# A change to a kernel

A Trainium2 kernel in raw Bass. Each change is traced through the code before it is run; then its result is given, and at the end why.

## The inputs

The reference program's inputs, by name, type and shape:

~~~text
x: float32 [8, 256, 128]
ctx_1024: float32 [8, 512, 128]
L0_attn_Wq: float32 [128, 128]
L0_attn_bq: float32 [128]
L0_attn_Wk: float32 [128, 128]
L0_attn_bk: float32 [128]
L0_attn_Wv: float32 [128, 128]
L0_attn_bv: float32 [128]
L0_attn_Wo: float32 [128, 128]
L0_attn_bo: float32 [128]
L0_xattn_Wq: float32 [128, 128]
L0_xattn_bq: float32 [128]
L0_xattn_Wk: float32 [128, 128]
L0_xattn_bk: float32 [128]
L0_xattn_Wv: float32 [128, 128]
L0_xattn_bv: float32 [128]
L0_xattn_Wo: float32 [128, 128]
L0_xattn_bo: float32 [128]
L0_ffn_router_w: float32 [8, 128]
L0_ffn_gate_w: float32 [8, 352, 128]
L0_ffn_up_w: float32 [8, 352, 128]
L0_ffn_down_w: float32 [8, 128, 352]
~~~

## The kernel

This version passes the check below. Parts that the changes do not touch are left out, as marked.

~~~python
# ... lines 1 to 3 stand in the diff
F32 = mybir.dt.float32
F32R = mybir.dt.float32r
BF16 = mybir.dt.bfloat16
I32 = mybir.dt.int32
U32 = mybir.dt.uint32
ALU = mybir.AluOpType
ACT = mybir.ActivationFunctionType
AX = mybir.AxisListType
P = 128
LN_EPS = 1e-5
H, E = 16, 8
G, J = 4, 4
NP = 3
PIECES_OF_ROWS = ((0, 0), (1, 0), (2, 0), (0, 1), (1, 1), (2, 1), (0, 2), (1, 2))
U = H // 2
SCALE = 1.0 / float(E) ** 0.5
CEILING = 30.0
CH = 16
END = ("y2", "x2T", "lg", "ct")
PROJ = ("q2", "k2", "v2", "nq", "nk")
SELF = ("qk1", "v1", "s1", "p1T", "y1", "x1T")
TURN = ("T0", "T1", "aT")
SLOTS = {0: (("q2", "Y"), ("k2", "X")), 1: (("qk1", "Y"), ("T0", "X"), ("T1", "Y")), 2: (("aT", "X"), ("worst", "Y")),
# ... lines 27 to 34 stand in the diff
def parts(i, B):
    return ((END if 1 <= i <= B else ()) + (PROJ if 0 <= i + 1 < B else ()) + (SELF if 0 <= i + 2 < B else ())
            + (TURN if i == B else ()) + (("worst",) if i == B else ())
# ... lines 38 to 50 stand in the diff
        return
    eng.compute_val(count)
    eng.wait_ge(w["sem"], w["n"])
    eng.wait_ge(sem, count)
def routing_buffers(sb, QT, NE):
    r = {n: sb(n, [P, QT, NE]) for n in ("rank", "position", "mine")}
    r["chosen"] = sb("chosen", [P, QT, NE], BF16)
    r.update({n: sb(n, [P, QT]) for n in ("top", "first", "slot_f")})
# ... lines 59 to 61 left out
    QT, NE = r["rank"].shape[1:]
    link(V.tensor_reduce(r["top"][:], logits, AX.X, ALU.max))
    for n in range(QT):
        last = V.scalar_tensor_tensor(r["rank"][:, n], logits[:, n], r["top"][:, n:n + 1], route["rank"], ALU.is_equal, ALU.mult)
    link(last)
    link(V.tensor_reduce(r["first"][:], r["rank"][:], AX.X, ALU.max))
    return V.tensor_tensor(r["chosen"][:], r["rank"][:], r["first"][:].unsqueeze(2).broadcast_to([P, QT, NE]), ALU.is_equal)
def count_chosen(mm, bank, r, w):
    NE = r["rank"].shape[2]
    first, second = r["chosen"][:, 0], r["chosen"][:, 1]
# ... lines 72 to 78 left out
    QT, NE = r["rank"].shape[1:]
# ... lines 80 to 110 left out
    link(V.tensor_tensor(r["before"][:], r["tiles"][:], r["ends"][:], ALU.subtract))
# ... lines 112 to 117 left out
def fill_up(eng, w, experts_, tiles, filled_up):
    NE, NT = w["list"]["over"].shape[1:]
    for e in experts_:
        start = e * (NT + 1) * P
        row = eng.value_load(w["list"]["next_slot"][0:1, e:e + 1], min_val=start, max_val=start + (NT + 1 - tiles) * P)
        eng.dma_start(w["slots"][bass.ds(row, tiles * P)].rearrange("(n p) c -> p n c", p=P),
                      w["empty"][:].unsqueeze(1).broadcast_to([P, tiles, w["empty"].shape[1]])).then_inc(filled_up, 16)
ROUTE_LINKS = 7
def attention(nc, ctx, w, io):
    B, S, D = io["x"].shape
# ... lines 128 to 143 stand in the diff
    v1 = sb("v1", [P, QT, D])
    negmax1 = sb("negmax1", [P, QT])
    shift1 = sb("shift1", [P, QT])
    p1 = sb("p1", [P, QT, S])
    sum1 = sb("sum1", [P, QT])
    rsum1 = sb("rsum1", [P, QT])
    p1T = sb("p1T", [P, QT, S])
    bv_cols = sb("bv_cols", [P, P])
    wvo = sb("wvo", [P, 2, D])
# ... lines 153 to 155 left out
    ve1 = sb("ve1", [P, QT])
    rstd1 = sb("rstd1", [P, QT])
    x1 = sb("x1", [P, QT, D])
    ctxb = sb("ctxb", [P, SC])
    qsplit = sb("qsplit", [P, NP, S], BF16)
    ksplit = sb("ksplit", [P, NP, SC], BF16)
    qrest = sb("qrest", [P, S])
    krest = sb("krest", [P, SC])
    sq = sb("sq", [P, S], BF16)
    sk = sb("sk", [P, SC], BF16)
    kst = sb("kst", [P, 2, U, SC], BF16)
    qst = sb("qst", [P, 2, 2, U, S], BF16)
    vaug = sb("vaug", [P, 2, KT, H, 32])
# ... lines 169 to 174 left out
    att_rows = sb("att_rows", [P, QT, E, H])
# ... lines 176 to 182 left out
    x2T = sb("x2T", [P, S])
    half = sb("half", [P, QT])
# ... lines 185 to 187 left out
    qd = nc.dram_tensor("q_parts", [NP, P, S], BF16).ap()
    step_of_numbers = sb("step_of_numbers", [P, QT, 4], I32)
    od = nc.dram_tensor("outputs_and_sums", [P, G, S], F32).ap()
    psS = ctx.enter_context(nc.psum_tensor("psS", [P, 2, J * S], F32))
# ... lines 192 to 200 stand in the diff
    tokens_ready, routed, chosen_ready, slots_ready = (
        sem(n) for n in ("tokens_ready", "routed", "chosen_ready", "slots_ready"))
    next_ready, listed, filled_up = sem("next_slots_ready"), sem("listed"), sem("filled_up")
    half_set, rden_rows_ready = sem("half_set"), sem("rden_rows_ready")
    negmax_ready, shift_ready, rsum_ready = sem("negmax_ready"), sem("shift_ready"), sem("rsum_ready")
    t1_ready, st1_ready, mv1_ready, ve1_ready, x1_ready = (
        sem(n) for n in ("t1_ready", "st1_ready", "mv1_ready", "ve1_ready", "x1_ready"))
    t2_ready, st2_ready, mv2_ready, ve2_ready, x2_ready = (
# ... lines 209 to 215 stand in the diff
    prod = sb("norm_products", [P, B])
    worst = sb("worst", [P, 1])
    worst_all = sb("worst_all", [1, 1])
    sq_ready, sk_ready = sem("sq_ready"), sem("sk_ready")
    heads_ready, vaug_cleared = sem("heads_ready"), sem("vaug_cleared")
    qd_in, kst_in, qst_in, qst_cleared = (sem(n) for n in ("qd_in", "kst_in", "qst_in", "qst_cleared"))
    ROWS = len(PIECES_OF_ROWS)
# ... lines 223 to 245 stand in the diff
                load_rows(i + 3)
            if i == B:
                sp.wait_ge(next_ready, 1)
                fill_up(sp, w, range(NE // 2), QT + 1, filled_up)
            if "attended" in steps:
                sp.wait_ge(o_taken, 2 * i)
# ... lines 252 to 261 stand in the diff
                    sp.wait_ge(aT_ready, i - 1)
# ... lines 263 to 293 stand in the diff
        def mm_whole(out_, l, r, start=True, stop=True, **k):
# ... lines 295 to 302 left out
        def step(name, i, p):
# ... lines 304 to 329 stand in the diff
                for kt in range(QT):
                    for n in range(QT):
# ... lines 332 to 338 stand in the diff
            elif name == "x1T":
                pe.wait_ge(x1_ready, i + 3)
# ... lines 341 to 347 stand in the diff
                last = mm(bank[:], w["wk2"][:], ctxb[:])
            elif name == "v2":
                for n in range(KT):
                    last = mm(bank[:, n * D:(n + 1) * D], ctxb[:, n * P:(n + 1) * P], w["wv2"][:])
            elif name == "nq":
                if i == -1:
                    pe.wait_ge(heads_ready, 1)
                pe.wait_ge(sq_ready, i + 2)
                last = mm(bank[:, 0:S], w["heads"][:], sq[:])
            elif name == "nk":
                pe.wait_ge(sk_ready, i + 2)
# ... lines 359 to 367 left out
            elif name == "ct":
                pe.wait_ge(chosen_ready, i)
                last = count_chosen(mm, bank, r, w)
            elif name in ("T0", "T1"):
                n = int(name == "T1")
                pe.wait_ge(o_taken, 2 * i)
# ... lines 374 to 390 stand in the diff
                pe.wait_ge(kst_in, KST_IN * (i + 1))
                pe.wait_ge(qst_in, QST_IN * (i + 1))
            if c >= 2 or i > 0:
                pe.wait_ge(probs_ready, CH * i + c - 1)
            for jj in range(J // 2):
                u = J // 2 * g + jj
                for n in range(P // 32):
                    last = mm_whole(psS[32 * n:32 * n + 32, c % 2, jj * 2 * S:(jj + 1) * 2 * S],
                              kst[:, p, u, kt * P + 32 * n:kt * P + 32 * n + 32], qst[:, p, :, u, :], tile_position=(0, 32 * n))
            last.then_inc(scores_done, 1)
# ... lines 401 to 409 left out
        def one(i, p, steps):
            cross = 0 <= i < B
            for c in range(CH):
                if cross and c + 1 < CH:
                    scores(i, p, c + 1)
                if cross and c == CH - 1 and "k2" in steps:
                    scores(i + 1, 1 - p, 0)
                for name, _ in SLOTS.get(c, ()):
                    if name in steps:
# ... lines 419 to 431 stand in the diff
                if cross:
                    act.wait_ge(scores_done, CH * i + c + 1)
                    if c >= NP2 or i > 0:
                        act.wait_ge(pv_done, CH * i + c + 1 - NP2)
# ... lines 436 to 460 stand in the diff
        fill_up(act, w, range(NE // 2, NE), QT + 1, filled_up)
    @block.vector
# ... lines 463 to 477 stand in the diff
                last = V.bn_stats(st[:, n, :], src[:, n, :])
            last.then_inc(st_ready, 1)
            wait_apart(dve, w, st_ready, count)
# ... lines 481 to 483 left out
            dve.wait_ge(mv_ready, count)
            V.tensor_scalar(ve[:], mv[:, :, 1], LN_EPS, None, ALU.add).then_inc(ve_ready, 1)
        def outputs(half, count):
            dve.wait_ge(pv_done, count)
            V.tensor_copy(oS[:, 2 * half:2 * half + 2], psO[:, 2 * half:2 * half + 2]).then_inc(o_taken, 1)
        def step(name, i, p):
            if name == "k2":
                if i >= 0:
                    dve.wait_ge(kst_in, KST_IN * (i + 1))
                    dve.wait_ge(sk_ready, i + 1)
                split("k2", i, ksplit, krest, SC, w["bcol"][:, 3:4], khigh_ready)
            elif name == "q2":
                if i >= 0:
                    dve.wait_ge(qd_in, QD_IN * (i + 1))
                    dve.wait_ge(sq_ready, i + 1)
                split("q2", i, qsplit, qrest, S, w["bcol"][:, 2:3], qhigh_ready)
            elif name == "v2":
# ... lines 501 to 518 stand in the diff
                bank = read(name, i)
                V.tensor_reduce(negmax1[:], bank[:].rearrange("p (t k) -> p t k", t=QT), AX.X, ALU.max,
                                negate=True).then_inc(negmax_ready, 1)
# ... lines 522 to 536 stand in the diff
                dve.wait_ge(rsum_ready, i + 3)
                for n in range(QT):
                    last = V.scalar_tensor_tensor(t1[:, n, :], bank[:, n * D:(n + 1) * D], rsum1[:, n:n + 1], xb[:, n, :],
# ... lines 540 to 546 stand in the diff
                n = int(name == "T1")
# ... lines 548 to 564 stand in the diff
                links = [0 if name == "lg" else 3]
                def link(ins):
                    links[0] += 1
                    ins.then_inc(routed, 1)
                    dve.wait_ge(routed, ROUTE_LINKS * (i - 1) + links[0])
# ... lines 570 to 581 stand in the diff
            elif name == "attended":
# ... lines 583 to 585 left out
                V.tensor_tensor(aT[:], oT[:, 0], rden[:], ALU.mult).then_inc(aT_ready, 1)
            elif name == "x1":
                dve.wait_ge(rstd1_ready, i + 3)
                if i > -2:
                    dve.wait_ge(x1b_ready, i + 2)
                for n in range(QT):
                    last = V.tensor_scalar(x1[:, n, :], t1[:, n, :], mv1[:, n, 0:1], rstd1[:, n:n + 1], ALU.subtract, ALU.mult)
                last.then_inc(x1_ready, 1)
# ... lines 594 to 604 left out
            elif name == "outputs1":
                outputs(1, CH * i)
                if i == B:
                    V.tensor_tensor(prod[:], w["qnorm"][:], w["knorm"][:], ALU.mult).then_inc(norms_ready, 1)
# ... lines 609 to 615 stand in the diff
            for name in DVE_ORDER:
                if name in steps:
                    step(name, i, p)
        dve.wait_ge(w["sem"], w["n"])
        dve.wait_ge(w["first_in"], 16 * len(w["first_loads"]))
        V.tensor_scalar(bv_cols[:], w["route_consts"]["ones"], w["bcol"][:, 4:5], None, ALU.mult).then_inc(bv_ready, 1)
        V.tensor_copy(w["heads"][:], w["same_head"]).then_inc(heads_ready, 1)
# ... lines 623 to 628 stand in the diff
            steps[0] += 1
            ins.then_inc(listed, 1)
            dve.wait_ge(listed, steps[0])
        list_tiles(V, link, w)
# ... lines 633 to 661 stand in the diff
            if "y2" in steps:
# ... lines 663 to 672 stand in the diff
            pool.wait_ge(x2_ready, i)
            for n in range(QT):
                Q.indirect_dma_start(out=w["slots"], out_offset=bass.IndirectOffsetOnAxis(ap=r["slot"][:, n:n + 1], axis=0),
                                     in_=x2s[:, n, :], in_offset=None).then_inc(w["scattered"], 16)
        def x1b_of(b):
            return w["x1b"][:, bass.ds(b, 1)].rearrange("p b t d -> p (b t) d")
        Q.memset(half[:], -0.5).then_inc(half_set, 1)
        Q.memset(qst[:].rearrange("p b h u s -> p (b h u s)").bitcast(F32), 0.0).then_inc(qst_cleared, 1)
        Q.memset(vaug[:, :, :, :, 2 * E:32], 0.0).then_inc(vaug_cleared, 1)
        Q.memset(vaug[:, :, :, :, E:2 * E], 1.0).then_inc(vaug_cleared, 1)
        Q.memset(w["empty"][:, 0:D], 0.0).then_inc(w["empty_ready"], 1)
        Q.iota(w["empty"][:, D:D + 4].bitcast(I32), [[0, 4]], base=B * S, channel_multiplier=1).then_inc(w["empty_ready"], 1)
        numbers = x2s[:, :, D:D + 4].bitcast(I32)
# ... lines 686 to 691 stand in the diff
def exact_attention(nc, ctx, w, io):
    B, S, D = io["x"].shape
    SC = io["ctxT"].shape[1] // B
    QT, KT = S // P, SC // P
    CHUNKS, MAXIMA = G * KT, H * QT
    def sb(name, shape, dt=F32):
        return ctx.enter_context(nc.sbuf_tensor(name, shape, dt))
    def sem(name):
        return w["whole"].enter_context(nc.semaphore("e_" + name))
    ctxb = sb("e_ctxb", [P, SC])
    qsplit = sb("e_qsplit", [P, 2, S], F32R)
    ksplit = sb("e_ksplit", [P, 2, SC], F32R)
    kst = sb("e_kst", [P, G, SC], F32R)
    qst = sb("e_qst", [P, G, J, S], F32R)
    vaug = sb("e_vaug", [P, KT, H, 32])
# ... lines 707 to 723 left out
    x2T = sb("e_x2T", [P, S])
    half = sb("e_half", [P, QT])
    qd = nc.dram_tensor("e_q_parts", [2, P, S], F32).ap()
# ... lines 727 to 729 left out
    psO = ctx.enter_context(nc.psum_tensor("e_psO", [P, G, S], F32))
    psX = ctx.enter_context(nc.psum_tensor("e_psX", [P, 512], F32))
    psY = ctx.enter_context(nc.psum_tensor("e_psY", [P, 512], F32))
    vaug_cleared, start = sem("vaug_cleared"), sem("batch_may_start")
    names = ("q2", "k2", "v2", "mT", "T0", "T1", "aT", "y2", "x2T", "lg", "ct")
    done = {n: sem(n + "_done") for n in names}
    took = {n: sem(n + "_taken") for n in names}
    ctx_in, kd_in, qd_in, md_in = sem("ctx_in"), sem("k_parts_out"), sem("q_parts_out"), sem("m_parts_out")
    kst_in, qst_in, mst_in = sem("kst_in"), sem("qst_in"), sem("m_rows_in")
    max_done, max_taken, scores_done, probs_ready, pv_done = (
        sem(n) for n in ("max_scores_done", "maximum_taken", "scores_done", "probs_ready", "pv_done"))
    o_taken, ve2_ready, rstd2_ready, x2_ready, step_done = (
        sem(n) for n in ("o_taken", "ve2_ready", "rstd2_ready", "x2_ready", "dve_step_done"))
# ... lines 743 to 747 left out
    def for_batches(eng, one, prepare=lambda: None, finish=lambda: None):
        eng.wait_ge(w["decided"], 1)
        flag = eng.value_load(w["unbounded"][0:1, 0:1], min_val=0, max_val=1)
        with eng.If(flag > 0):
            eng.drain().then_inc(entered, 1)
            eng.wait_ge(entered, ENGINES)
            prepare()
            with eng.Fori(0, B) as b:
                eng.wait_ge(start, b + CLEARED)
                one(b)
            eng.wait_ge(start, B + CLEARED)
            finish()
            eng.drain().then_inc(left, 1)
# ... lines 761 to 765 left out
    def _(sp):
# ... lines 767 to 793 left out
        for_batches(sp, one, finish=finish)
    @block.tensor
    def _(pe):
        def mm(out_, l, r, start_=True, stop=True, **k):
            return nc.tensor.matmul(out_, l, r, start=start_, stop=stop, **k)
# ... lines 799 to 858 left out
    def _(act):
# ... lines 860 to 867 left out
    def _(dve):
        V = nc.vector
# ... lines 870 to 874 left out
        def one(b):
# ... lines 876 to 880 left out
            def read(name, bank):
                dve.wait_ge(done[name], b + 1)
                return bank
# ... lines 884 to 890 left out
            V.tensor_tensor(vaug[:, :, :, 0:E], read("v2", psX)[:].rearrange("p (t h e) -> p t h e", t=KT, h=H),
                            w["bv2"][:].rearrange("p (h e) -> p h e", h=H).unsqueeze(1).broadcast_to([P, KT, H, E]),
                            ALU.add).then_inc(took["v2"], 1)
# ... lines 894 to 903 left out
            for n, (name, bank) in enumerate((("T0", psX), ("T1", psY))):
                T = read(name, bank)[:].rearrange("p (h c) -> p h c", c=32)
# ... lines 906 to 922 left out
            V.tensor_copy(x2T[:], read("x2T", psX)[:, 0:S]).then_inc(took["x2T"], 1)
# ... lines 924 to 939 left out
    def _(pool):
        Q = nc.gpsimd
# ... lines 942 to 959 left out
def experts_buffers(nc, ctx, w, NS, D, F):
    FC = w["down"].shape[2]
    def sb(name, shape, dt=F32):
        return ctx.enter_context(nc.sbuf_tensor(name, shape, dt))
# ... lines 964 to 967 left out
def experts(nc, ctx, w, io):
    out = io["out"].rearrange("b s d -> (b s) d")
    NTOK, D = out.shape
    NT, NE, F = NTOK // P, w["gu"].shape[1], w["gu"].shape[2] // 2
# ... lines 972 to 974 left out
    def sem(name):
        return w["whole"].enter_context(nc.semaphore("x_" + name))
# ... lines 977 to 981 left out
    psY = ctx.enter_context(nc.psum_tensor("psYs", [P, 2, 512], F32))
    psX = ctx.enter_context(nc.psum_tensor("psXs", [P, 512], F32))
# ... lines 984 to 990 left out
        sem(n) for n in ("st3_ready", "mv3_ready", "ve3_ready", "rstd3_ready", "y3_ready"))
# ... lines 992 to 995 left out
    def _(dve):
        V = nc.vector
# ... lines 998 to 1026 left out
    def _(pe):
        def mm(out_, l, r, start=True, stop=True):
            return nc.tensor.matmul(out_, l, r, start=start, stop=stop)
        which = [pe.alloc_register(f"expert_of_tile{n}") for n in range(3)]
# ... lines 1031 to 1112 left out
        Q = nc.gpsimd
# ... lines 1114 to 1127 left out
def decoder_layer(nc, x, xT, ctxT, first_weights, weights, bias_rows, gate_up, down, out):
    B, S, D = x.shape
    NT = B * S // P
    NE, F = down.shape[0], down.shape[1]
    NS = NT + NE - 1
    io = {"x": x, "xT": xT, "ctxT": ctxT, "out": out}
    with ExitStack() as whole:
        def sb(name, shape, dt=F32):
            return whole.enter_context(nc.sbuf_tensor(name, shape, dt))
# ... lines 1137 to 1153 left out
        w["qnorm"], w["knorm"] = sb("qnorm", [P, B]), sb("knorm", [P, B])
        w["x1b"] = sb("x1b", [P, B, S // P, D])
        w["x1T"] = sb("x1T", [P, B, S])
# ... lines 1157 to 1174 left out
        w["background"] += [(w["down"][0:F - whole_tiles, :, F // P, :], down[:, whole_tiles:, :].rearrange("e k n -> k e n")),
                            (w["slots"][NE * (NT + 1) * P:], w["empty"][:])]
        w["sem"] = whole.enter_context(nc.semaphore("weights_in"))
        w["background_in"] = whole.enter_context(nc.semaphore("background_in"))
        w["empty_ready"] = whole.enter_context(nc.semaphore("empty_ready"))
# ... lines 1180 to 1189 left out
def _laid_out(x, ctx_1024, **inputs):
    import numpy as np
    plain = np.ascontiguousarray
    B, S, D = x.shape
    NE, F, _ = inputs["L0_ffn_gate_w"].shape
# ... lines 1195 to 1202 left out
    half, element, pair = p // U % 2, p // H, p % U
# ... lines 1204 to 1237 left out
~~~

## The check

Each version is built for the chip and then run in the instruction-level simulator with its race detector on. The run must end, and the outputs must be finite and agree with the reference within bounds. A version can fail by a data race, a semaphore race, a deadlock, NaN or inf, wrong values, a read of memory that it has not written, or a refusal by the build. The simulator fills memory that was never written with NaN and refuses most reads of bytes that still belong to an earlier tile. The race detector takes semaphore waits and drains, with what follows from them, as order. Queue order serves between TensorE's matmuls and transposes, except in the row-tile case below; on another engine it does not order a compute instruction's write after an earlier compute instruction's read, whatever the distance. It also counts as data races, when nothing orders them, two engines on one PSUM bank and 32-partition quadrant, reads included; two matmuls from different row tiles of one tiling mode into one bank and quadrant; and two Pool instructions in which different Q7 cores both read or both write the same 16 partitions, the cores being counted from each operand's start partition. A wait on an engine's compute instruction covers its earlier compute instructions. Most reads of SBUF or PSUM bytes last written under another tensor's name are refused, padding included.

## Change 1, to the kernel above

~~~diff
--- before.py
+++ after.py
@@ -1,3 +1,4 @@
+import itertools
 from contextlib import ExitStack
 import concourse.bass as bass
 from concourse import mybir
@@ -27,8 +28,12 @@
          3: (("s1", "Y"), ("v2", "X")), 5: (("v1", "Y"), ("p1T", "X")), 7: (("y2", "Y"),), 8: (("y1", "X"),), 10: (("x2T", "X"),),
          11: (("nq", "Y"),), 12: (("lg", "X"),), 13: (("nk", "Y"),), 14: (("ct", "X"),), 15: (("x1T", "Y"),)}
 ORDER = tuple(s for n in range(CH) for s in SLOTS.get(n, ()))
-BANK = dict(ORDER)
 SLOT = {step: n for n, steps in SLOTS.items() for step, _ in steps}
+OPENING = (("qk1", -2, "Y"), ("k2", -1, "X"), ("s1", -2, "Y"), ("v2", -1, "X"), ("qk1", -1, "Z"), ("p1T", -2, "X"), ("v1", -2, "Y"),
+           ("y1", -2, "X"), ("s1", -1, "Y"), ("x1T", -2, "X"), ("q2", -1, "X"), ("p1T", -1, "X"), ("v1", -1, "Y"), ("y1", -1, "X"),
+           ("nk", -1, "Y"), ("nq", -1, "X"), ("x1T", -1, "Y"))
+DVE_OPENING = (("k2", -1), ("s1", -2), ("v2", -1), ("p1T", -2), ("v1", -2), ("y1", -2), ("y1_statistics", -2), ("s1", -1), ("x1", -2),
+               ("x1T", -2), ("q2", -1), ("p1T", -1), ("v1", -1), ("y1", -1), ("y1_statistics", -1), ("nk", -1), ("nq", -1), ("x1", -1), ("x1T", -1))
 EXP_BEFORE = {"qk1": 2, "s1": 4}
 DVE_ORDER = ("outputs1", "T0", "T1", "aT", "worst", "q2", "k2", "s1", "v2", "attended", "v1", "p1T", "y2", "y2_statistics", "y1", "x2", "outputs0",
              "x2T", "y1_statistics", "nq", "lg", "x1", "nk", "ct", "x1T")
@@ -38,13 +43,12 @@
             + (("attended",) if 1 <= i < B else ()) + (("outputs0",) if 0 <= i < B else ()) + (("outputs1",) if 1 <= i <= B else ())
             + (("x1", "y1_statistics") if 0 <= i + 2 < B else ()) + (("x2", "y2_statistics") if 1 <= i <= B else ()))
 def fill_numbers(B):
-    at, count = {}, {"X": 0, "Y": 0}
-    for i in range(-2, B + 1):
-        for step, bank in ORDER:
-            if step in parts(i, B):
-                count[bank] += 1
-                at[step, i] = count[bank]
-    return at
+    at, bank_of, count = {}, {}, {"X": 0, "Y": 0, "Z": 0}
+    rounds = [(step, i, bank) for i in range(B + 1) for step, bank in ORDER if step in parts(i, B)]
+    for step, i, bank in OPENING + tuple(rounds):
+        count[bank] += 1
+        at[step, i], bank_of[step, i] = count[bank], bank
+    return at, bank_of
 def wait_apart(eng, w, sem, count):
     if isinstance(count, int):
         eng.wait_ge(sem, count)
@@ -128,16 +132,14 @@
     SC = io["ctxT"].shape[1] // B
     QT, KT = S // P, SC // P
     x_t = io["x"].rearrange("b (t p) d -> b p t d", p=P)
-    at = fill_numbers(B)
-    def number(step, i, back=0):
-        return at[step, i - back]
+    at, bank_of = fill_numbers(B)
     def x1T_of(b):
         return w["x1T"][:, bass.ds(b, 1)].rearrange("p b s -> p (b s)")
     def sb(name, shape, dt=F32):
         return ctx.enter_context(nc.sbuf_tensor(name, shape, dt))
     def sem(name):
         return w["whole"].enter_context(nc.semaphore(name))
-    xTb = sb("xTb", [P, S])
+    xTb = sb("xTb", [P, 2, S])
     xrow = sb("xrow", [P, QT, D])
     xb = sb("xb", [P, QT, D])
     qkT1 = sb("qkT1", [P, 2, S])
@@ -192,9 +194,13 @@
     psO = ctx.enter_context(nc.psum_tensor("psO", [P, G, S], F32))
     psX = ctx.enter_context(nc.psum_tensor("psX", [P, 512], F32))
     psY = ctx.enter_context(nc.psum_tensor("psY", [P, 512], F32))
-    ps = {"X": psX, "Y": psY}
-    filled = {"X": sem("X_filled"), "Y": sem("Y_filled")}
-    taken = {"X": sem("X_taken"), "Y": sem("Y_taken")}
+    ps = {"X": psX, "Y": psY, "Z": psO[:, 2:4].rearrange("p g s -> p (g s)")}
+    filled = {bank: sem(bank + "_filled") for bank in ps}
+    taken = {bank: sem(bank + "_taken") for bank in ps}
+    def filled_by(step, i):
+        return filled[bank_of[step, i]], at[step, i]
+    def taken_from(step, i):
+        return taken[bank_of[step, i]], at[step, i]
     xT_in, xrow_in, ctx_in = sem("xT_in"), sem("xrow_in"), sem("ctx_in")
     xb_ready, rstd1_ready, x1b_ready, rstd2_ready = (
         sem(n) for n in ("xb_ready", "rstd1_ready", "x1b_ready", "rstd2_ready"))
@@ -209,7 +215,7 @@
         sem(n) for n in ("t2_ready", "st2_ready", "mv2_ready", "ve2_ready", "x2_ready"))
     qhigh_ready, khigh_ready, rden_ready = sem("qhigh_ready"), sem("khigh_ready"), sem("rden_ready")
     qmid_ready, kmid_ready, qlow_ready, klow_ready = (sem(n) for n in ("qmid_ready", "kmid_ready", "qlow_ready", "klow_ready"))
-    w["banks_taken"] = [(taken[bank], max(n for (step, _), n in at.items() if BANK[step] == bank)) for bank in ("X", "Y")]
+    w["banks_taken"] = [(taken[bank], max(n for (step, i), n in at.items() if bank_of[step, i] == bank)) for bank in ("X", "Y")]
     o_out, att_in, aT_ready = sem("outputs_out"), sem("outputs_in"), sem("aT_ready")
     bv_ready, wvo_done, wvo_ready = sem("bv_cols_ready"), sem("wvo_done"), sem("wvo_ready")
     norms_ready, worst_ready, worst_all_ready = sem("norm_products_ready"), sem("worst_ready"), sem("worst_of_all_ready")
@@ -223,23 +229,55 @@
     QD_IN, QST_IN, KST_IN = 16, 6 * 16, ROWS * 16
     scores_done, probs_ready, pv_done, o_taken = (sem(n) for n in ("scores_done", "probs_ready", "pv_done", "o_taken"))
     block = w["block"]
+    def load_q(eng, i, q, halves):
+        eng.wait_ge(qd_in, QD_IN * (i + 2))
+        for first in range(0, ROWS, NP):
+            n = min(NP, ROWS - first)
+            for half in halves:
+                eng.dma_start(qst[16 * first + half:16 * (first + n):2, q, half].rearrange("p u s -> p (u s)"),
+                              qd[0:n].rearrange("n (e h u) s -> h (n e) (u s)", h=2, u=U)[half]).then_inc(qst_in, 16)
     def rounds(eng, one):
-        for i in range(-2, B + 1):
+        for i in range(B + 1):
             one(i, i % 2, parts(i, B))
     @block.sync
     def _(sp):
         for dst, src in w["first_loads"]:
             sp.dma_start(dst, src).then_inc(w["first_in"], 16)
-        load_x = lambda b: sp.dma_start(xTb[:], io["xT"][:, bass.ds(b * S, S)]).then_inc(xT_in, 16)
+        load_x = lambda b: sp.dma_start(xTb[:, b % 2], io["xT"][:, bass.ds(b * S, S)]).then_inc(xT_in, 16)
         load_rows = lambda b: sp.dma_start(xrow[:], x_t[bass.ds(b, 1)].rearrange("b p t d -> p (b t) d")).then_inc(xrow_in, 16)
         load_ctx = lambda b: sp.dma_start(ctxb[:], io["ctxT"][:, bass.ds(b * SC, SC)]).then_inc(ctx_in, 16)
+        def load_next_x(i):
+            if i + 4 < B:
+                sp.wait_ge(*filled_by("v1", i))
+                load_x(i + 4)
+        def store_q(i):
+            sp.wait_ge(qlow_ready, i + 2)
+            sp.dma_start(qd.rearrange("n p s -> p n s"), qsplit[:]).then_inc(qd_in, 16)
+        def move_k(i, q):
+            sp.wait_ge(klow_ready, i + 2)
+            for n, (_, piece) in enumerate(PIECES_OF_ROWS):
+                sp.dma_start(kst[16 * n:16 * n + 16, q], ksplit[:, piece]).then_inc(kst_in, 16)
+        def load_background():
+            for dst, src in itertools.islice(background, 1):
+                sp.dma_start(dst, src).then_inc(w["background_in"], 16)
+        background = iter(w["background"])
         load_x(0)
+        load_ctx(0)
         load_rows(0)
-        load_ctx(0)
-        def load_next_x(i):
-            if i + 3 < B:
-                sp.wait_ge(filled[BANK["v1"]], number("v1", i))
-                load_x(i + 3)
+        load_x(1)
+        sp.wait_ge(xb_ready, 1)
+        load_rows(1)
+        load_background()
+        move_k(-1, 0)
+        sp.wait_ge(*filled_by("v2", -1))
+        load_ctx(1)
+        load_next_x(-2)
+        store_q(-1)
+        sp.wait_ge(qst_cleared, 1)
+        load_q(sp, -1, 0, (0,))
+        sp.wait_ge(xb_ready, 2)
+        load_rows(2)
+        load_next_x(-1)
         def one(i, p, steps):
             if 0 < i + 3 < B:
                 sp.wait_ge(xb_ready, i + 3)
@@ -252,10 +290,6 @@
                 if i > 1:
                     sp.wait_ge(att_in, 32 * (i - 1))
                 sp.dma_start(od, oS[:]).then_inc(o_out, 16)
-            if i == 0:
-                sp.wait_ge(w["empty_ready"], 2)
-                for dst, src in w["background"]:
-                    sp.dma_start(dst, src).then_inc(w["background_in"], 16)
             if "attended" in steps:
                 sp.wait_ge(o_out, 16 * i)
                 if i > 1:
@@ -263,31 +297,20 @@
                 for n in range(2):
                     rows = od.rearrange("(j r) g s -> r g j s", j=J)[E * n:E * n + E]
                     sp.dma_start(oT[:, n], rows.rearrange("e g j s -> (e g) j s")).then_inc(att_in, 16)
-            if i == -2:
-                load_next_x(i)
             if "k2" in steps:
                 q = 1 - p
-                if i >= 0:
-                    sp.wait_ge(qst_in, QST_IN * (i + 1))
-                sp.wait_ge(qlow_ready, i + 2)
-                sp.dma_start(qd.rearrange("n p s -> p n s"), qsplit[:]).then_inc(qd_in, 16)
+                sp.wait_ge(qst_in, QST_IN * (i + 1))
+                store_q(i)
                 if i >= 1:
                     sp.wait_ge(scores_done, CH * i)
-                sp.wait_ge(klow_ready, i + 2)
-                for n, (_, piece) in enumerate(PIECES_OF_ROWS):
-                    sp.dma_start(kst[16 * n:16 * n + 16, q], ksplit[:, piece]).then_inc(kst_in, 16)
-                sp.wait_ge(qd_in, QD_IN * (i + 2))
-                if i == -1:
-                    sp.wait_ge(qst_cleared, 1)
-                for first in range(0, ROWS, NP):
-                    n = min(NP, ROWS - first)
-                    for half in range(2):
-                        sp.dma_start(qst[16 * first + half:16 * (first + n):2, q, half].rearrange("p u s -> p (u s)"),
-                                     qd[0:n].rearrange("n (e h u) s -> h (n e) (u s)", h=2, u=U)[half]).then_inc(qst_in, 16)
+                move_k(i, q)
+                load_q(sp, i, q, (0, 1))
+                sp.wait_ge(*filled_by("v2", i))
                 if i + 2 < B:
-                    sp.wait_ge(filled[BANK["v2"]], number("v2", i))
                     load_ctx(i + 2)
                 load_next_x(i)
+                sp.wait_ge(w["empty_ready"], 2)
+                load_background()
         rounds(sp, one)
     @block.tensor
     def _(pe):
@@ -304,26 +327,26 @@
             beside_scores = 0 <= i < B
             mm = mm_columns if beside_scores else mm_whole
             turn = turn_columns if beside_scores else nc.tensor.transpose
-            bank = ps[BANK[name]]
-            fill = number(name, i)
+            bank = ps[bank_of[name, i]]
+            fill = at[name, i]
             if fill > 1:
-                pe.wait_ge(taken[BANK[name]], fill - 1)
+                pe.wait_ge(taken[bank_of[name, i]], fill - 1)
             if name == "qk1":
                 pe.wait_ge(xT_in, 16 * (i + 3))
-                mm(bank[:, 0:S], w["wq1"], xTb[:])
-                last = mm(bank[:, S:2 * S], w["wk1"], xTb[:])
+                mm(bank[:, 0:S], w["wq1"], xTb[:, i % 2])
+                last = mm(bank[:, S:2 * S], w["wk1"], xTb[:, i % 2])
             elif name == "v1":
                 if i == -2:
                     pe.wait_ge(wvo_ready, 1)
                 for n in range(QT):
-                    last = mm(bank[:, n * D:(n + 1) * D], xTb[:, n * P:(n + 1) * P], wvo[:, 0])
+                    last = mm(bank[:, n * D:(n + 1) * D], xTb[:, i % 2, n * P:(n + 1) * P], wvo[:, 0])
             elif name == "s1":
                 if i == -2:
                     pe.wait_ge(w["sem"], w["n"])
                     mm(psO[:, 0, 0:D], w["wv1T"], w["wo1"])
                     pe.wait_ge(bv_ready, 1)
                     mm(psO[:, 0, D:2 * D], bv_cols[:], w["wo1"]).then_inc(wvo_done, 1)
-                pe.wait_ge(taken[BANK["qk1"]], number("qk1", i))
+                pe.wait_ge(*taken_from("qk1", i))
                 for n in range(QT):
                     last = mm(bank[:, n * S:(n + 1) * S], qkT1[:, 0, n * P:(n + 1) * P], qkT1[:, 1, :])
             elif name == "p1T":
@@ -332,7 +355,7 @@
                         last = turn(bank[:, kt * S + n * P:kt * S + (n + 1) * P],
                                                    p1[:, n, kt * P:(kt + 1) * P], w["ident"])
             elif name == "y1":
-                pe.wait_ge(taken[BANK["v1"]], number("v1", i))
+                pe.wait_ge(*taken_from("v1", i))
                 for n in range(QT):
                     for kt in range(QT):
                         last = mm(bank[:, n * D:(n + 1) * D], p1T[:, kt, n * P:(n + 1) * P], v1[:, kt, :], start=kt == 0, stop=kt == QT - 1)
@@ -341,7 +364,7 @@
                 for n in range(QT):
                     last = turn(bank[:, n * P:(n + 1) * P], x1[:, n, :], w["ident"])
             elif name == "q2":
-                pe.wait_ge(taken[BANK["x1T"]], number("x1T", i, 1))
+                pe.wait_ge(*taken_from("x1T", i - 1))
                 last = mm(bank[:, 0:S], w["wq2"][:], x1T_of(i + 1))
             elif name == "k2":
                 pe.wait_ge(ctx_in, 16 * (i + 2))
@@ -374,17 +397,17 @@
                 for g in range(G):
                     last = nc.tensor.transpose(bank[:, g * P:(g + 1) * P], oS[:, g, n * P:(n + 1) * P], w["ident"])
             elif name == "aT":
-                pe.wait_ge(taken[BANK["T1"]], number("T1", i))
+                pe.wait_ge(*taken_from("T1", i))
                 for n in range(QT):
                     last = nc.tensor.transpose(bank[:, n * P:(n + 1) * P], att_rows[:, n].rearrange("p e h -> p (e h)"), w["ident"])
             elif name == "worst":
                 pe.wait_ge(worst_ready, 1)
                 last = nc.tensor.transpose(bank[0:1, 0:P], worst[:], w["ident"])
             else:
-                pe.wait_ge(taken[BANK["x2T"]], number("x2T", i))
+                pe.wait_ge(*taken_from("x2T", i))
                 for n in range(QT):
                     last = mm(bank[:, NE * n:NE * (n + 1)], x2T[:, n * P:(n + 1) * P], w["router"][:])
-            last.then_inc(filled[BANK[name]], 1)
+            last.then_inc(filled[bank_of[name, i]], 1)
         def scores(i, p, c):
             g, kt = c // KT, c % KT
             if c == 0:
@@ -419,13 +442,26 @@
                         step(name, i, p)
                 if cross:
                     times_v(i, p, c)
-            if i == -1:
-                pe.wait_ge(vaug_cleared, 2)
-                scores(0, 0, 0)
         pe.wait_ge(w["first_in"], 16 * len(w["first_loads"]))
+        for name, i, _ in OPENING:
+            step(name, i, i % 2)
+        pe.wait_ge(vaug_cleared, 2)
+        scores(0, 0, 0)
         rounds(pe, one)
     @block.scalar
     def _(act):
+        def projected(i):
+            bank = ps[bank_of["qk1", i]]
+            act.wait_ge(*filled_by("qk1", i))
+            nc.scalar.activation(qkT1[:, 0, :], bank[:, 0:S], ACT.Identity, bias=w["bcol"][:, 0:1])
+            nc.scalar.activation(qkT1[:, 1, :], bank[:, S:2 * S], ACT.Identity,
+                                 bias=w["bcol"][:, 1:2]).then_inc(taken[bank_of["qk1", i]], 1)
+        def exponentials(i):
+            act.wait_ge(shift_ready, i + 3)
+            for n in range(QT):
+                last = nc.scalar.activation(p1[:, n, :], ps[bank_of["s1", i]][:, n * S:(n + 1) * S], ACT.Exp, scale=SCALE,
+                                            bias=shift1[:, n:n + 1], accum_out=sum1[:, n:n + 1])
+            last.then_inc(taken[bank_of["s1", i]], 1)
         def one(i, p, steps):
             cross = 0 <= i < B
             for c in range(CH):
@@ -436,25 +472,22 @@
                     nc.scalar.activation(p2[:, c % NP2, :], psS[:, c % 2, :], ACT.Exp, scale=SCALE,
                                          bias=-CEILING).then_inc(probs_ready, 1)
                 if c == EXP_BEFORE["qk1"] and "qk1" in steps:
-                    bank = ps[BANK["qk1"]]
-                    act.wait_ge(filled[BANK["qk1"]], number("qk1", i))
-                    nc.scalar.activation(qkT1[:, 0, :], bank[:, 0:S], ACT.Identity, bias=w["bcol"][:, 0:1])
-                    nc.scalar.activation(qkT1[:, 1, :], bank[:, S:2 * S], ACT.Identity,
-                                         bias=w["bcol"][:, 1:2]).then_inc(taken[BANK["qk1"]], 1)
-                    if i == -2:
-                        act.wait_ge(wvo_done, 1)
-                        nc.scalar.activation(wvo[:].rearrange("p n d -> p (n d)"), psO[:, 0, 0:2 * D], ACT.Identity).then_inc(wvo_ready, 1)
+                    projected(i)
                 if c == EXP_BEFORE["s1"] and "s1" in steps:
-                    act.wait_ge(shift_ready, i + 3)
-                    for n in range(QT):
-                        last = nc.scalar.activation(p1[:, n, :], ps[BANK["s1"]][:, n * S:(n + 1) * S], ACT.Exp, scale=SCALE,
-                                                    bias=shift1[:, n:n + 1], accum_out=sum1[:, n:n + 1])
-                    last.then_inc(taken[BANK["s1"]], 1)
+                    exponentials(i)
         for dst, src in w["loads"]:
             act.dma_start(dst, src).then_inc(w["sem"], 16)
         act.wait_ge(half_set, 1)
         nc.scalar.activation(warm[:], half[:, 0:1], ACT.Exp)
         act.wait_ge(w["first_in"], 16 * len(w["first_loads"]))
+        projected(-2)
+        act.wait_ge(wvo_done, 1)
+        nc.scalar.activation(wvo[:].rearrange("p n d -> p (n d)"), psO[:, 0, 0:2 * D], ACT.Identity).then_inc(wvo_ready, 1)
+        exponentials(-2)
+        projected(-1)
+        exponentials(-1)
+        act.wait_ge(qst_cleared, 1)
+        load_q(act, -1, 0, (1,))
         rounds(act, one)
         act.wait_ge(next_ready, 1)
         act.wait_ge(w["empty_ready"], 2)
@@ -463,15 +496,15 @@
     def _(dve):
         V = nc.vector
         def read(name, i):
-            dve.wait_ge(filled[BANK[name]], number(name, i))
-            return ps[BANK[name]]
-        def took(name, ins):
-            ins.then_inc(taken[BANK[name]], 1)
+            dve.wait_ge(*filled_by(name, i))
+            return ps[bank_of[name, i]]
+        def took(name, i, ins):
+            ins.then_inc(taken[bank_of[name, i]], 1)
         def split(name, i, dst, rest, n, bias, high_ready):
             bank = read(name, i)
             V.tensor_scalar(dst[:, 0, :], bank[:, 0:n], bias, None, ALU.add).then_inc(high_ready, 1)
             dve.wait_ge(high_ready, i + 2)
-            took(name, V.scalar_tensor_tensor(rest[:], bank[:, 0:n], bias, dst[:, 0, :], ALU.add, ALU.subtract))
+            took(name, i, V.scalar_tensor_tensor(rest[:], bank[:, 0:n], bias, dst[:, 0, :], ALU.add, ALU.subtract))
         def statistics(src, src_ready, st, st_ready, mv, mv_ready, ve, ve_ready, count):
             dve.wait_ge(src_ready, count)
             for n in range(QT):
@@ -501,18 +534,18 @@
                 if i > 0:
                     dve.wait_ge(pv_done, CH * i)
                 bank = read(name, i)
-                took(name, V.tensor_tensor(vaug[:, 1 - p, :, :, 0:E], bank[:].rearrange("p (t h e) -> p t h e", t=KT, h=H),
+                took(name, i, V.tensor_tensor(vaug[:, 1 - p, :, :, 0:E], bank[:].rearrange("p (t h e) -> p t h e", t=KT, h=H),
                                            w["bv2"][:].rearrange("p (h e) -> p h e", h=H).unsqueeze(1).broadcast_to([P, KT, H, E]),
                                            ALU.add))
             elif name == "v1":
-                took(name, V.tensor_tensor(v1[:], read(name, i)[:, 0:QT * D].rearrange("p (t d) -> p t d", t=QT),
+                took(name, i, V.tensor_tensor(v1[:], read(name, i)[:, 0:QT * D].rearrange("p (t d) -> p t d", t=QT),
                                            wvo[:, 1:2].broadcast_to([P, QT, D]), ALU.add))
             elif name == "y2":
                 bank = read(name, i)
                 dve.wait_ge(x1b_ready, i)
                 V.tensor_tensor(t2[:], bank[:, 0:QT * D].rearrange("p (t d) -> p t d", t=QT), x1b_of(i - 1), ALU.add).then_inc(t2_ready, 1)
                 dve.wait_ge(t2_ready, i)
-                dve.sem_inc(taken[BANK[name]], 1)
+                dve.sem_inc(taken[bank_of[name, i]], 1)
             elif name == "y2_statistics":
                 statistics(t2, t2_ready, st2, st2_ready, mv2, mv2_ready, ve2, ve2_ready, i)
             elif name == "s1":
@@ -522,15 +555,15 @@
                 dve.wait_ge(negmax_ready, i + 3)
                 V.tensor_scalar(shift1[:], negmax1[:], SCALE, None, ALU.mult).then_inc(shift_ready, 1)
             elif name == "nq":
-                took(name, V.tensor_reduce(w["qnorm"][:, bass.ds(i + 1, 1)], read(name, i)[:, 0:S], AX.X, ALU.max))
+                took(name, i, V.tensor_reduce(w["qnorm"][:, bass.ds(i + 1, 1)], read(name, i)[:, 0:S], AX.X, ALU.max))
             elif name == "nk":
-                took(name, V.tensor_reduce(w["knorm"][:, bass.ds(i + 1, 1)], read(name, i)[:], AX.X, ALU.max))
+                took(name, i, V.tensor_reduce(w["knorm"][:, bass.ds(i + 1, 1)], read(name, i)[:], AX.X, ALU.max))
             elif name == "p1T":
                 bank = read(name, i)
                 V.reciprocal(rsum1[:], sum1[:]).then_inc(rsum_ready, 1)
-                took(name, V.tensor_copy(p1T[:].rearrange("p t d -> p (t d)"), bank[:]))
+                took(name, i, V.tensor_copy(p1T[:].rearrange("p t d -> p (t d)"), bank[:]))
             elif name == "x2T":
-                took(name, V.tensor_copy(x2T[:], read(name, i)[:, 0:S]))
+                took(name, i, V.tensor_copy(x2T[:], read(name, i)[:, 0:S]))
             elif name == "y1":
                 bank = read(name, i)
                 dve.wait_ge(xb_ready, i + 3)
@@ -540,7 +573,7 @@
                                                   ALU.mult, ALU.add)
                 last.then_inc(t1_ready, 1)
                 dve.wait_ge(t1_ready, i + 3)
-                dve.sem_inc(taken[BANK[name]], 1)
+                dve.sem_inc(taken[bank_of[name, i]], 1)
             elif name == "y1_statistics":
                 statistics(t1, t1_ready, st1, st1_ready, mv1, mv1_ready, ve1, ve1_ready, i + 3)
             elif name in ("T0", "T1"):
@@ -548,17 +581,17 @@
                 T = read(name, i)[:].rearrange("p (h c) -> p h c", c=32)
                 V.reciprocal(rden_rows[:, n, :], T[:, :, E]).then_inc(rden_rows_ready, 1)
                 dve.wait_ge(rden_rows_ready, n + 1)
-                took(name, V.tensor_tensor(att_rows[:, n].rearrange("p e h -> p h e"), T[:, :, 0:E],
+                took(name, i, V.tensor_tensor(att_rows[:, n].rearrange("p e h -> p h e"), T[:, :, 0:E],
                                            rden_rows[:, n, :].unsqueeze(2).broadcast_to([P, H, E]), ALU.mult))
             elif name == "aT":
                 V.tensor_copy(aT[:], read(name, i)[:, 0:S]).then_inc(aT_ready, 1)
                 dve.wait_ge(aT_ready, i)
-                dve.sem_inc(taken[BANK[name]], 1)
+                dve.sem_inc(taken[bank_of[name, i]], 1)
             elif name == "worst":
                 bank = read(name, i)
                 V.tensor_reduce(worst_all[:], bank[0:1, 0:P], AX.X, ALU.max).then_inc(worst_all_ready, 1)
                 dve.wait_ge(worst_all_ready, 1)
-                dve.sem_inc(taken[BANK[name]], 1)
+                dve.sem_inc(taken[bank_of[name, i]], 1)
                 V.tensor_scalar(w["unbounded"][:], worst_all[:], 0.98 * (CEILING / SCALE) ** 2, 0.0,
                                 ALU.is_le, ALU.is_equal).then_inc(w["decided"], 1)
             elif name in ("lg", "ct"):
@@ -570,12 +603,12 @@
                 bank = read(name, i)
                 if name == "lg":
                     choose(V, link, r, w["route_consts"], bank[:, 0:NE * QT].rearrange("p (t e) -> p t e", t=QT)).then_inc(chosen_ready, 1)
-                    dve.sem_inc(taken[BANK[name]], 1)
+                    dve.sem_inc(taken[bank_of[name, i]], 1)
                 else:
                     if i > 1:
                         dve.wait_ge(w["scattered"], 32 * (i - 1))
                     place_chosen(V, link, r, w, bank).then_inc(slots_ready, 1)
-                    dve.sem_inc(taken[BANK[name]], 1)
+                    dve.sem_inc(taken[bank_of[name, i]], 1)
                     if i == B - 1:
                         V.tensor_copy(w["list"]["next_slot"][:], w["next_slot"][0:1]).then_inc(next_ready, 1)
                     assert links[0] == ROUTE_LINKS
@@ -609,7 +642,7 @@
                     dve.wait_ge(norms_ready, 1)
                     V.tensor_reduce(worst[:], prod[:], AX.X, ALU.max).then_inc(worst_ready, 1)
             elif name == "x1T":
-                took(name, V.tensor_copy(x1T_of(i + 2), read(name, i)[:, 0:S]))
+                took(name, i, V.tensor_copy(x1T_of(i + 2), read(name, i)[:, 0:S]))
         def x1b_of(b):
             return w["x1b"][:, bass.ds(b, 1)].rearrange("p b t d -> p (b t) d")
         def one(i, p, steps):
@@ -623,6 +656,8 @@
         V.tensor_copy(w["counting"][:, 0], w["route_consts"]["earlier"])
         V.tensor_copy(w["counting"][:, 1], w["route_consts"]["ones"])
         V.tensor_copy(w["next_slot"][:], w["route_consts"]["region"])
+        for name, i in DVE_OPENING:
+            step(name, i, i % 2)
         rounds(dve, one)
         steps = [0]
         def link(ins):
@@ -633,29 +668,46 @@
     @block.gpsimd
     def _(pool):
         Q = nc.gpsimd
+        def rows_and_bias(i):
+            pool.wait_ge(xrow_in, 16 * (i + 3))
+            if i > -2:
+                pool.wait_ge(t1_ready, i + 2)
+            Q.tensor_tensor(xb[:], xrow[:], w["bo1"][:].unsqueeze(1).broadcast_to([P, QT, D]), ALU.add).then_inc(xb_ready, 1)
+        def pieces_of_q(i):
+            pool.wait_ge(*taken_from("q2", i))
+            Q.tensor_copy(qsplit[:, 1, :], qrest[:]).then_inc(qmid_ready, 1)
+            pool.wait_ge(qmid_ready, i + 2)
+            Q.tensor_tensor(qsplit[:, 2, :], qrest[:], qsplit[:, 1, :], ALU.subtract).then_inc(qlow_ready, 1)
+        def pieces_of_k(i):
+            pool.wait_ge(*taken_from("k2", i))
+            Q.tensor_copy(ksplit[:, 1, :], krest[:]).then_inc(kmid_ready, 1)
+            pool.wait_ge(kmid_ready, i + 2)
+            Q.tensor_tensor(ksplit[:, 2, :], krest[:], ksplit[:, 1, :], ALU.subtract).then_inc(klow_ready, 1)
+        def square_of_q(i):
+            if i >= 0:
+                pool.wait_ge(*filled_by("nq", i - 1))
+            Q.tensor_tensor(sq[:], qsplit[:, 0, :], qsplit[:, 0, :], ALU.mult).then_inc(sq_ready, 1)
+        def square_of_k(i):
+            if i >= 0:
+                pool.wait_ge(*filled_by("nk", i - 1))
+            Q.tensor_tensor(sk[:], ksplit[:, 0, :], ksplit[:, 0, :], ALU.mult).then_inc(sk_ready, 1)
+        def root1(i):
+            pool.wait_ge(ve1_ready, i + 3)
+            Q.tensor_tensor(rstd1[:], ve1[:], half[:], ALU.pow).then_inc(rstd1_ready, 1)
+        def x1_and_bias(i):
+            pool.wait_ge(x1_ready, i + 3)
+            Q.tensor_tensor(x1b_of(i + 2), x1[:], w["bo2"][:].unsqueeze(1).broadcast_to([P, QT, D]), ALU.add).then_inc(x1b_ready, 1)
         def one(i, p, steps):
             if "qk1" in steps:
-                pool.wait_ge(xrow_in, 16 * (i + 3))
-                if i > -2:
-                    pool.wait_ge(t1_ready, i + 2)
-                Q.tensor_tensor(xb[:], xrow[:], w["bo1"][:].unsqueeze(1).broadcast_to([P, QT, D]), ALU.add).then_inc(xb_ready, 1)
+                rows_and_bias(i)
             if "k2" in steps:
-                pool.wait_ge(taken[BANK["q2"]], number("q2", i))
-                Q.tensor_copy(qsplit[:, 1, :], qrest[:]).then_inc(qmid_ready, 1)
-                pool.wait_ge(qmid_ready, i + 2)
-                Q.tensor_tensor(qsplit[:, 2, :], qrest[:], qsplit[:, 1, :], ALU.subtract).then_inc(qlow_ready, 1)
-                pool.wait_ge(taken[BANK["k2"]], number("k2", i))
-                Q.tensor_copy(ksplit[:, 1, :], krest[:]).then_inc(kmid_ready, 1)
-                pool.wait_ge(kmid_ready, i + 2)
-                Q.tensor_tensor(ksplit[:, 2, :], krest[:], ksplit[:, 1, :], ALU.subtract).then_inc(klow_ready, 1)
+                pieces_of_q(i)
+                pieces_of_k(i)
             if i > 1 and "y2" in steps:
                 scatter(i - 1)
             if "k2" in steps:
-                if i >= 0:
-                    for name in ("nq", "nk"):
-                        pool.wait_ge(filled[BANK[name]], number(name, i, 1))
-                Q.tensor_tensor(sq[:], qsplit[:, 0, :], qsplit[:, 0, :], ALU.mult).then_inc(sq_ready, 1)
-                Q.tensor_tensor(sk[:], ksplit[:, 0, :], ksplit[:, 0, :], ALU.mult).then_inc(sk_ready, 1)
+                square_of_q(i)
+                square_of_k(i)
             if i > 1 and "y2" in steps:
                 pool.wait_ge(w["scattered"], 32 * (i - 1))
                 Q.tensor_tensor(numbers, numbers, step_of_numbers[:], ALU.add).then_inc(tokens_ready, 1)
@@ -663,10 +715,8 @@
                 pool.wait_ge(ve2_ready, i)
                 Q.tensor_tensor(rstd2[:], ve2[:], half[:], ALU.pow).then_inc(rstd2_ready, 1)
             if "qk1" in steps:
-                pool.wait_ge(ve1_ready, i + 3)
-                Q.tensor_tensor(rstd1[:], ve1[:], half[:], ALU.pow).then_inc(rstd1_ready, 1)
-                pool.wait_ge(x1_ready, i + 3)
-                Q.tensor_tensor(x1b_of(i + 2), x1[:], w["bo2"][:].unsqueeze(1).broadcast_to([P, QT, D]), ALU.add).then_inc(x1b_ready, 1)
+                root1(i)
+                x1_and_bias(i)
         def scatter(i):
             pool.wait_ge(slots_ready, i)
             pool.wait_ge(tokens_ready, i)
@@ -686,6 +736,16 @@
         Q.iota(numbers, [[P, QT], [0, 4]], base=0, channel_multiplier=1).then_inc(tokens_ready, 1)
         Q.iota(step_of_numbers[:], [[0, QT], [0, 4]], base=S, channel_multiplier=0)
         pool.wait_ge(w["sem"], w["n"])
+        rows_and_bias(-2)
+        pieces_of_k(-1)
+        square_of_k(-1)
+        root1(-2)
+        x1_and_bias(-2)
+        rows_and_bias(-1)
+        pieces_of_q(-1)
+        square_of_q(-1)
+        root1(-1)
+        x1_and_bias(-1)
         rounds(pool, one)
         pool.wait_ge(filled_up, 16 * NE)
         scatter(B)
~~~

### Trace

1. The hunks, in order.
 - Import of `itertools`.
 - `BANK` goes. `OPENING` and `DVE_OPENING` give hand-written orders for rounds -2 and -1, with a third bank "Z".
 - `fill_numbers` returns `at` and `bank_of`.
 - `xTb` grows from [P, S] to [P, 2, S].
 - `ps["Z"]` is `psO[:, 2:4]`, with semaphores Z_filled and Z_taken. `filled_by` and `taken_from` are helpers.
 - `banks_taken` still covers X and Y.
 - `load_q` is shared between SP and ACT. `rounds` starts at 0.
 - SP gets a prologue: `load_x(0)`, `load_ctx(0)`, `load_rows(0)`, `load_x(1)`, later loads, and background loads one at a time.
 - PE runs OPENING, then `scores(0, 0, 0)`. ACT runs `projected` and `exponentials` twice, then `load_q` for half 1.
 - DVE runs DVE_OPENING. Pool code becomes helpers run in a hand-written order.

2. Fill numbers of OPENING.
 - X: k2(-1)=1, v2(-1)=2, p1T(-2)=3, y1(-2)=4, x1T(-2)=5, q2(-1)=6, p1T(-1)=7, y1(-1)=8, nq(-1)=9.
 - Y: qk1(-2)=1, s1(-2)=2, v1(-2)=3, s1(-1)=4, v1(-1)=5, nk(-1)=6, x1T(-1)=7.
 - Z: qk1(-1)=1.
 PE waits for `fill - 1` on each bank. The takers run in this order: on X, DVE k2, v2, p1T, y1, x1T, q2, p1T, y1, nq; on Y, ACT qk1, ACT s1(-2), DVE v1(-2), ACT s1(-1), DVE v1(-1), nk, x1T. The counts agree.

3. Could the openings deadlock? Pool does `rows_and_bias(-2)`, `pieces_of_k(-1)`, `square_of_k(-1)`, and `root1(-2)` after the DVE statistics. `x1_and_bias(-2)` needs x1(-2), which DVE issues after s1(-1). s1(-1) needs `taken_from("qk1", -1)`, which ACT gives after `exponentials(-2)`. `rows_and_bias(-1)` needs xrow_in 32, and SP issues that load after xb_ready 1. q2(-1) needs x1T(-2) taken. `store_q(-1)` then gets qlow_ready 1. No cycle is found among the printed lines.

4. Does bank Z collide with the wvo matmuls? They write `psO[:, 0, 0:2D]`, while Z is groups 2 and 3. `psX` is 512 columns and `kt * S` with QT = 2 fills it, so S = 256. Groups 0 and 1 are then one 2 KiB bank and groups 2 and 3 the next. ACT's Z read ends before PE's s1(-1), which waits `taken_from("qk1", -1)`. Later writes of psO by PE follow that wait.

5. Single buffers that rounds -2 and -1 reuse.
 - `qkT1`: ACT rewrites it for -1 after `filled_by("qk1", -1)`. PE issues that after s1(-2), and a wait on an engine's compute instruction covers its earlier compute instructions.
 - `p1` and `sum1`: `exponentials(-1)` waits shift_ready 2, which DVE gives after s1(-1) is filled. That follows p1T(-2) on PE and DVE's reciprocal.
 - `t1`: DVE's y1(-1) write must follow x1(-2)'s read. DVE waited for x1T(-2) filled, and PE issued that after `pe.wait_ge(x1_ready, 1)`.
 - `v1`: filled Y5 follows y1(-2) on PE.
 - `x1`: x1(-1) waits x1b_ready 1, and x1T(-2) was already read.

6. nk(-1) now runs before nq(-1), and only nq is printed with the `heads_ready` wait. Is `w["heads"]` ready? PE has waited X taken from DVE's k2(-1). DVE copied `heads` before DVE_OPENING, so the wait covers it.

7. k2(-1) is now PE's second step, ahead of s1(-2), which holds `pe.wait_ge(w["sem"], w["n"])`. It reads `w["wk2"][:]` after only `first_in`, xT_in 16 and ctx_in 16. If `wk2` is among `w["loads"]`, this read is unordered against its DMA; if it is in `first_loads`, it is covered. The lines that fill these lists are left out, so this stays open.

8. `xTb` indices. `load_x(b)` writes half b % 2, and round i reads batch i + 2 in half i % 2, so the parities agree. `load_x(i + 4)` overwrites half i % 2 after `filled_by("v1", i)`, the last reader. The bytes are safe against overwriting.

9. The count on `xT_in`. SP issues `load_x(0)` and `load_x(1)` with only `load_ctx(0)` and `load_rows(0)` between them and no wait. Each adds 16 to the same semaphore. PE's first step waits `pe.wait_ge(xT_in, 16 * (i + 3))` with i = -2, so 16, and then reads `xTb[:, 0]`. Can the 16 come from something other than load 0? Two DMAs are in flight, with 32 increments to come. The Trainium skill's DMA page says that each engine posts its own increments, that completion is not FIFO per issuing engine, and that two DMAs in flight on one semaphore can fill each other's count. It asks for one semaphore per slot in flight. Nothing holds load 1 back until PE has passed 16.

10. Does anything else hold load 1? The first SP wait is `sp.wait_ge(xb_ready, 1)`, after `load_x(1)`. Before the change, the next x load waited for v1 filled, which PE does only after its wait on the previous load. That ordering is now gone for the first pair.

11. Does it recur? `load_x(2)` waits for v1(-2) filled. PE has by then passed qk1(-1), hence xT_in 32, so it is safe. `load_x(3)` waits for v1(-1) filled, which needs only 32 reached, and qk1(0) waits 48. Whether the same fault returns if B > 3 stays open.

12. Other shared semaphores.
 - `ctx_in`: `load_ctx(1)` follows `filled_by("v2", -1)`, so PE passed 16.
 - `xrow_in`: `load_rows(1)` follows xb_ready 1.
 - `qst_in`: three DMAs from SP and three from ACT give 96. The first wait is for the whole 96, and the next `load_q` comes after SP's own `wait_ge(qst_in, 96)`.
 - `kst_in`: 128 in total, waited in full. In round 0, `move_k(0)` adds to it; SP has waited qst_in but not kst_in, while DVE's split of k2 waits kst_in 128 before klow_ready 2. That orders it.
 - `background_in`: its waits are left out.

13. Half 1 of `qst` is loaded by ACT after qst_cleared and qd_in 16, and half 0 by SP after the same. The destination rows are disjoint (step 2, start 0 or 1).

14. Weighing. Step 9 is met at PE's first matmul on every schedule: a wait for 16 while 32 increments from two unordered DMAs are in flight. That is a wait that different increments can meet. The same gap also leaves the read of `xTb[:, 0]` unordered against load 0, but the ambiguous count is the root. The possible unordered read of `wk2` (step 7) comes one step later and rests on unprinted lines. The forecast is a semaphore race on `xT_in`.

Verdict before the run: it fails with a semaphore race (chance of passing: 14 in 100).

### Result

The version failed with a semaphore race.

~~~text
SemaphoreRace: PE (I-373) waits for semaphore $113 xT_in >= 16, which can be met by SP (I-53) (incremented it to 16) and also by SP (I-56) (incremented it to 32): on hardware the wait may pass after either.
~~~

## Why change 1 failed

Another version passed the same check. Against the failing version:

~~~diff
--- before.py
+++ after.py
@@ -201,7 +201,8 @@
         return filled[bank_of[step, i]], at[step, i]
     def taken_from(step, i):
         return taken[bank_of[step, i]], at[step, i]
-    xT_in, xrow_in, ctx_in = sem("xT_in"), sem("xrow_in"), sem("ctx_in")
+    xT_in = [sem("xT_in0"), sem("xT_in1")]
+    xrow_in, ctx_in = sem("xrow_in"), sem("ctx_in")
     xb_ready, rstd1_ready, x1b_ready, rstd2_ready = (
         sem(n) for n in ("xb_ready", "rstd1_ready", "x1b_ready", "rstd2_ready"))
     tokens_ready, routed, chosen_ready, slots_ready = (
@@ -243,7 +244,7 @@
     def _(sp):
         for dst, src in w["first_loads"]:
             sp.dma_start(dst, src).then_inc(w["first_in"], 16)
-        load_x = lambda b: sp.dma_start(xTb[:, b % 2], io["xT"][:, bass.ds(b * S, S)]).then_inc(xT_in, 16)
+        load_x = lambda b: sp.dma_start(xTb[:, b % 2], io["xT"][:, bass.ds(b * S, S)]).then_inc(xT_in[b % 2], 16)
         load_rows = lambda b: sp.dma_start(xrow[:], x_t[bass.ds(b, 1)].rearrange("b p t d -> p (b t) d")).then_inc(xrow_in, 16)
         load_ctx = lambda b: sp.dma_start(ctxb[:], io["ctxT"][:, bass.ds(b * SC, SC)]).then_inc(ctx_in, 16)
         def load_next_x(i):
@@ -332,7 +333,7 @@
             if fill > 1:
                 pe.wait_ge(taken[bank_of[name, i]], fill - 1)
             if name == "qk1":
-                pe.wait_ge(xT_in, 16 * (i + 3))
+                pe.wait_ge(xT_in[i % 2], 16 * ((i + 2) // 2 + 1))
                 mm(bank[:, 0:S], w["wq1"], xTb[:, i % 2])
                 last = mm(bank[:, S:2 * S], w["wk1"], xTb[:, i % 2])
             elif name == "v1":
@@ -342,7 +343,6 @@
                     last = mm(bank[:, n * D:(n + 1) * D], xTb[:, i % 2, n * P:(n + 1) * P], wvo[:, 0])
             elif name == "s1":
                 if i == -2:
-                    pe.wait_ge(w["sem"], w["n"])
                     mm(psO[:, 0, 0:D], w["wv1T"], w["wo1"])
                     pe.wait_ge(bv_ready, 1)
                     mm(psO[:, 0, D:2 * D], bv_cols[:], w["wo1"]).then_inc(wvo_done, 1)
@@ -350,6 +350,7 @@
                 for n in range(QT):
                     last = mm(bank[:, n * S:(n + 1) * S], qkT1[:, 0, n * P:(n + 1) * P], qkT1[:, 1, :])
             elif name == "p1T":
+                pe.wait_ge(*taken_from("s1", i))
                 for kt in range(QT):
                     for n in range(QT):
                         last = turn(bank[:, kt * S + n * P:kt * S + (n + 1) * P],
@@ -367,6 +368,8 @@
                 pe.wait_ge(*taken_from("x1T", i - 1))
                 last = mm(bank[:, 0:S], w["wq2"][:], x1T_of(i + 1))
             elif name == "k2":
+                if i == -1:
+                    pe.wait_ge(w["sem"], w["n"])
                 pe.wait_ge(ctx_in, 16 * (i + 2))
                 last = mm(bank[:], w["wk2"][:], ctxb[:])
             elif name == "v2":
~~~

The rule is in the message and in the Trainium skill's DMA page: two DMAs in flight on one semaphore make a count below their total ambiguous. `load_x(0)` and `load_x(1)` both end in `.then_inc(xT_in, 16)`, and SP issues both before its first printed wait in that stretch, `sp.wait_ge(xb_ready, 1)`. PE's first OPENING step, qk1 at i = -2, waits for 16 * (-2 + 3) = 16, while 32 increments are on their way. The message names this: I-53 takes `xT_in` to 16, I-56 to 32, and PE's wait for 16 may pass after either.

Before the change `load_x(1)` came from `load_next_x(-2)`, behind v1(-2) filled, so PE had already passed 16.

The repair makes `xT_in` a pair, increments `xT_in[b % 2]`, and waits on `xT_in[i % 2]` for `16 * ((i + 2) // 2 + 1)`: 16 on semaphore 0, 16 on semaphore 1, then 32 on semaphore 0. The next load on a semaphore follows v1 filled two rounds earlier, after PE's wait there, so each count has one meaning. This is a cure.

A chip could be harmed. The DMA page says that engines finish independently and that a later DMA's increments can fill an earlier one's count, with stale partitions observed on trn2. PE could then read an incomplete `xTb[:, 0]`.

The trace in hindsight. The forecast was right. Step 9 decided it, with the right semaphore, the count of 16 against 32, and the skill's rule; step 10 names the lost protection.

Step 5 is incomplete: it tests only the overwriting of `p1` and `sum1`. PE's p1T(-2) waits for X taken 2, given by DVE's v2(-1), and nothing printed in the failing version makes it wait for `exponentials(-2)`, which writes `p1`. That read is likely a second race, not run; the passing version adds `pe.wait_ge(*taken_from("s1", i))` before it.

Step 7 and the `background_in` remark in step 12 rest on left-out lines, and the result does not settle them. The passing version does move `pe.wait_ge(w["sem"], w["n"])` from s1(-2) ahead of k2(-1), which would order the read that step 7 doubts. The recurrence that step 11 asks about was not run; the passing version has a semaphore per half.

To carry over. When a buffer is doubled and its second load is issued before the first has been waited for, check whether both DMAs increment one semaphore; each load in flight that is waited for separately needs its own. When steps are reordered by hand, check also that each read still follows its producer.
